# A change to a kernel

A Trainium2 kernel in raw Bass. Each change is traced through the code before it is run; then its result is given, and at the end why.

## The inputs

From the reference program:

~~~python
kernel_name = 'mk_decoder_preln_d1_seqx_r4_d7d0c3'
~~~

The reference program's inputs, by name, type and shape:

~~~text
x: float32 [16, 256, 256]
ctx_1024: float32 [16, 256, 256]
L0_attn_Wq: float32 [256, 256]
L0_attn_Wk: float32 [256, 256]
L0_attn_Wv: float32 [256, 256]
L0_attn_Wo: float32 [256, 256]
L0_attn_omega: float32 [128, 64]
L0_attn_W1: float32 [256, 1024]
L0_attn_b1: float32 [1024]
L0_attn_W2: float32 [1024, 256]
L0_attn_b2: float32 [256]
L0_attn_gamma: float32 [256]
L0_attn_beta: float32 [256]
L0_xattn_edge_index: int32 [2, 16]
L0_xattn_Wq: float32 [256, 256]
L0_xattn_bq: float32 [256]
L0_xattn_Wk: float32 [256, 256]
L0_xattn_bk: float32 [256]
L0_xattn_Wv: float32 [256, 256]
L0_xattn_bv: float32 [256]
L0_ffn_Wg: float32 [16, 256]
L0_ffn_W1: float32 [16, 256, 176]
L0_ffn_W2: float32 [16, 176, 256]
L0_ffn_W3: float32 [16, 256, 176]
~~~

## The kernel

This version passes the check below. Parts that the changes do not touch are left out, as marked.

~~~python
from contextlib import ExitStack
import concourse.bass as bass
from concourse import mybir
F32 = mybir.dt.float32
F32R = mybir.dt.float32r
I32 = mybir.dt.int32
BF16 = mybir.dt.bfloat16
ALU = mybir.AluOpType
ACT = mybir.ActivationFunctionType
AX_X = mybir.AxisListType.X
P = 128
LN_EPS = 1e-5
ATTN_LN_EPS = 1e6
FEAT_EPS = 1e-6
def decoder(nc, x, ctxT, WqT, WkT, Wv, Wo, omegaT, W1, b1, W2, b2, gamma, beta,
            xWqT, xbq, xWkT, xbk, xWvT, xbv, WgT, E1, E3, E2, out):
    NSEQ, S, D = x.shape
    DC = D // P
    TS = S // P
    NT = NSEQ * TS
    DH, M = omegaT.shape
    H = D // DH
    FF = W1.shape[1]
    FC = FF // P
    NE = WgT.shape[1]
# ... lines 26 to 28 left out
    TOPK = 2
    SLOT_TILES = NT * TOPK + NE
    NASSIGN = NT * P * TOPK
    SCORE_SCALE = float(D) ** -0.5
    PHI_SCALE = float(M) ** -0.5
    PROJ_SCALE = float(DH) ** -0.25
    V1W = DH + 1
# ... lines 36 to 54 stand in the diff
            return stack.enter_context(nc.sbuf_tensor(name, shape, dt))
        def sem(name):
            return stack.enter_context(nc.semaphore(name))
        X = sb("X", [P, NT, D])
        wg_sb = sb("wg_sb", [P, DC, NE])
# ... lines 60 to 68 left out
        ident = sb("ident", [P, P])
        mask = sb("mask", [P, ATW])
        before = sb("before", [P, P])
# ... lines 72 to 75 left out
        eps_attn = sb("eps_attn", [P, TS])
        feat_eps = sb("feat_eps", [P, 1])
# ... lines 78 to 84 stand in the diff
        hot = sb("hot", [P, TOPK, TS, NE])
        best, pick = sb("best", [P, TOPK, TS]), sb("pick", [P, TOPK, TS])
        counts = sb("counts", [P, 2 * TS, NE])
# ... lines 88 to 94 stand in the diff
        rstd = sb("rstd", [P, 4, TS])
        nmax = sb("nmax", [P, 4, H])
        den = sb("den", [P, TS, H])
        rden = sb("rden", [P, TS, H])
# ... lines 99 to 102 left out
        gap, egap, gden = (sb(n, [P, TS]) for n in ("gap", "egap", "gden"))
        need_i, need_s = sb("need_i", [P, NE], I32), sb("need_s", [P, NE], I32)
        total, need, cum_a, cum_b, ended, ended_need = (sb(n, [P, NE]) for n in (
            "total", "need", "cum_a", "cum_b", "ended", "ended_need"))
# ... lines 107 to 118 stand in the diff
        first_round = sb("first_round", [16, GB, GB])
        added_need = sb("added_need", [1, 2, SLOT_TILES], I32)
        early_scope = ExitStack()
        def sb1(name, shape, dt=F32, scope=early_scope):
            return scope.enter_context(nc.sbuf_tensor(name, shape, dt))
        def pair(name, n):
            return tuple(sb1(f"{name}_{part}", [P, n], F32R)[:, :] for part in ("hi", "lo"))
        def cut(tiles, pattern, **sizes):
            return tuple(t.rearrange(pattern, **sizes) for t in tiles)
        wq, wk = (cut(pair(n, DC * H * M), "p (c n) -> p c n", c=DC) for n in ("wq", "wk"))
# ... lines 129 to 139 left out
        with ExitStack() as raw_scope:
            raw_wT = sb1("raw_wT", [DH, 2 * H * D + M], F32, raw_scope)
            raw_v, raw_o = (sb1(f"raw_{n}", [P, DC, D], F32, raw_scope) for n in "vo")
            raw_w1 = sb1("raw_w1", [P, DC, FF], F32, raw_scope)
            raw_w2 = sb1("raw_w2", [P, FC, D], F32, raw_scope)
            raw_xq, raw_xk, raw_xv = (sb1(f"raw_x{n}", [P, DC, D], F32, raw_scope) for n in "qkv")
        fT = cut(pair("fT", FC * S), "p (f s) -> p f s", f=FC)
        freed_cols += 2 * FC * S
        xn2T, qT, v2, prT, ctx = (cut(pair(n, DC * S), "p (c s) -> p c s", c=DC) for n in (
            "xn2T", "qT", "v2", "prT", "ctx"))
        xwq, xwv = (cut(pair(n, DC * D), "p (c n) -> p c n", c=DC) for n in ("xwq", "xwv"))
        xn_next, xn, attn, y, xn2, pr, xn3, xn3T, ctx_raw = (sb1(n, [P, TS, D])[:, :, :] for n in (
            "xn_next", "xn", "attn", "y", "xn2", "pr", "xn3", "xn3T", "ctx_raw"))
        wrow = sb1("wrow", [P, D])
# ... lines 154 to 162 stand in the diff
        e13_sb = sb("e13_sb", [P, DC, NE, 2 * INTER])
        assert attn_cols == DC * NE * 2 * INTER + QE * D
        e2_tmp_a = sb("e2_tmp_a", [P, QE, D], F32R)
        e2a = tuple(sb(f"e2a_{part}", [P, NE, D], F32R)[:, :, :] for part in ("hi", "lo"))
        e2b = sb("e2b", [P, NE, D], F32R)[:, :, :]
        e2_tmp = (e2_tmp_a, sb("e2_tmp_b", [P, QE, D], F32R))
        assert freed_cols == attn_cols + 3 * NE * D + QE * D
        narrow = sb("narrow", [P, 17 * 512])
        place = [0]
        def carve(n):
# ... lines 173 to 193 stand in the diff
            "split_hi", "split_lo", "pool_split_lo", "b1_ps", "b1_ready"))
        xnT_hi, attnT_hi, hT_hi, xn2T_hi, qT_hi, v2_hi, prT_hi, ctx_hi = (sem(f"{n}_hi_ready") for n in (
# ... lines 196 to 203 left out
        xn_ready, z_ready, xn2_ready, xn3_ready = sem("xn_ready"), sem("z_ready"), sem("xn2_ready"), sem("xn3_ready")
# ... lines 205 to 221 left out
        av_ps, xbv_ready, x2_ready = sem("av_ps"), sem("xbv_ready"), sem("x2_ready")
        xn3T_ps, xn3T_ready = sem("xn3T_ps"), sem("xn3T_ready")
        logit_ps, logit_ready = sem("logit_ps"), sem("logit_ready")
# ... lines 225 to 237 stand in the diff
        hidT_ps, hidT_hi, hidT_ready, e2_ps, yg_ready = (sem(n) for n in (
            "hidT_ps", "hidT_hi_ready", "hidT_ready", "e2_ps", "yg_ready"))
# ... lines 240 to 246 stand in the diff
        def hold(eng, s, value):
            eng.wait_ge(s, value)
            eng.sem_inc(held)
        def in_turns(eng, turn):
            for i in range(3):
                turn(i, i, i - 1 if i >= 1 else None, i - 2 if i >= 2 else None, None, i + 1)
            with eng.Fori(3, NSEQ - 1) as i:
                turn(i, i, i - 1, i - 2, i - 3, i + 1)
            turn(NSEQ - 1, NSEQ - 1, NSEQ - 2, NSEQ - 3, NSEQ - 4, None)
            turn(NSEQ, None, NSEQ - 1, NSEQ - 2, NSEQ - 3, None)
            turn(NSEQ + 1, None, None, NSEQ - 1, NSEQ - 2, None)
            turn(NSEQ + 2, None, None, None, NSEQ - 1, None)
        def in_groups(step, eng, begin=None):
            for u in range(GB):
                step(u, u, False)
            with eng.Fori(0, (SLOT_TILES // GB - 2) // 2) as g:
                if begin is not None:
                    begin()
                for u in range(2 * GB):
                    step(g * 2 * GB + (GB + u), u % GB, False)
            if begin is not None:
                begin()
            for u in range(GB):
                step(SLOT_TILES - GB + u, u, True)
        def first(n):
            return isinstance(n, int) and n == 0
        def tiles_of(seq):
            return bass.ds(seq * TS, TS)
        block = stack.enter_context(nc.Block())
        @block.sync
        def _(sp):
            def load(dst, src, s):
                sp.dma_start(dst, src).then_inc(s, 16)
            def load_x(n):
                if not first(n):
                    sp.wait_ge(x_loaded, n * 16)
                sp.dma_start(X[:, tiles_of(n), :], x_v[:, tiles_of(n), :]).then_inc(x_loaded, 16)
# ... lines 284 to 299 left out
            load(bq_sb[:, :], xbq, cross_loaded)
            load(bk_sb[:, :], xbk, cross_loaded)
# ... lines 302 to 311 stand in the diff
                    for n, w in enumerate((E1, E3)):
                        load(e13_sb[:, c, :, n * INTER:(n + 1) * INTER],
                             w[:, c * P:(c + 1) * P, :].rearrange("e p i -> p e i"), em_loaded)
            def load_experts_down():
                sp.wait_ge(w2_ps, NSEQ)
                load(e2a[1].bitcast(F32), E2[:, 0:P, :].rearrange("e p d -> p e d"), e2_loaded)
                sp.wait_ge(e2b_zero, 1)
                for lo in (0, LO):
                    load(e2b[lo:lo + IR].bitcast(F32), E2[:, P:INTER, :].rearrange("e p d -> p e d"), e2_loaded)
            def turn(i, a, f, b, r, nxt):
                last_ffn = isinstance(i, int) and i == NSEQ
                if last_ffn:
# ... lines 324 to 329 stand in the diff
                        sp.dma_start(ctx_raw, ctx_v[:, bass.ds(b + 1, 1), :, :]
                                     .rearrange("p b c s -> p (b c) s")).then_inc(ctx_loaded, 16)
                    if last_ffn:
# ... lines 333 to 343 stand in the diff
                early = s if isinstance(s, int) and s < ADDING else ADDING
                if early == ADDING:
                    v = (u - ADDING) % GB
                    hold(sp, scattered[v], rows_added(s - ADDING, v))
                near = range(1, min(early, ADDING - 1) + 1)
                needs = [sp.value_load(added_need[0:1, k - 1, bass.ds(s, 1)], min_val=16,
                                       max_val=16 * (SLOT_TILES // GB + 1)) for k in near]
# ... lines 351 to 356 stand in the diff
            for n in range(0, COPIES, 2):
                sp.dma_start(out_parts[n], sum_parts[n]).then_inc(out_stored, 16)
        @block.gpsimd
        def _(pool):
            pool.memset(ones[:, :], 1.0).then_inc(blank, 1)
            pool.memset(halfneg[:, :], -0.5).then_inc(const_ready, 1)
            pool.memset(eps_ln[:, :], LN_EPS).then_inc(const_ready, 1)
            pool.memset(eps_attn[:, :], ATTN_LN_EPS).then_inc(const_ready, 1)
            pool.memset(feat_eps[:, :], FEAT_EPS).then_inc(const_ready, 1)
            pool.memset(v1[:, :, :, DH:V1W], 1.0).then_inc(const_ready, 1)
            pool.memset(mask[:, :], 1.0).then_inc(blank, 1)
            pool.wait_ge(blank, 2)
            pool.affine_select(out=ident[:, :], in_=ones[:, :], compare_op=ALU.is_equal, fill=0.0, base=0,
                               pattern=[[-1, P]], channel_multiplier=1).then_inc(const_ready, 1)
            pool.affine_select(out=before[:, :], in_=ones[:, :], compare_op=ALU.is_gt, fill=0.0, base=0,
                               pattern=[[1, P]], channel_multiplier=-1).then_inc(const_ready, 1)
            for lo in (0, S):
                pool.affine_select(out=mask[:, lo:lo + P], in_=mask[:, lo:lo + P], compare_op=ALU.is_ge, fill=0.0,
                                   base=0, pattern=[[1, P]], channel_multiplier=-1).then_inc(const_ready, 1)
            fl = {"allow_small_or_imprecise_dtypes": True}
            pool.iota(back[:, :, :], pattern=[[0, TS], [-1, NE]], base=NE, channel_multiplier=0, **fl)\
                .then_inc(const_ready, 1)
# ... lines 379 to 391 stand in the diff
            pool.wait_ge(const_ready, N_CONST)
            def root(n, seq, eps):
                pool.wait_ge(mv_ready[n], seq + 1)
                pool.tensor_tensor(veps[:, n, :], mv[:, n, :, 1], eps[:, :], ALU.add).then_inc(veps_ready[n], 1)
                pool.wait_ge(veps_ready[n], seq + 1)
                pool.tensor_tensor(rstd[:, n, :], veps[:, n, :], halfneg[:, :], ALU.pow).then_inc(rstd_ready[n], 1)
            def add_bias(seq, row, after, done):
                hold(pool, after, seq + 1)
                xs = X[:, tiles_of(seq), :]
                pool.tensor_tensor(xs, xs, row[:, :].unsqueeze(1).broadcast_to([P, TS, D]), ALU.add).then_inc(done, 1)
            def split_ctx(seq):
                hold(pool, ctx_loaded, (seq + 1) * 16)
                pool.tensor_copy(ctx[0], ctx_raw).then_inc(ctx_hi, 1)
                hold(pool, ctx_hi, seq + 1)
                pool.tensor_tensor(ctx[1], ctx_raw, ctx[0].bitcast(F32), ALU.subtract).then_inc(ctx_ready, 1)
            RANK_STEPS = 3 + 4
            def place_rows(r):
                step = [0]
                def then(ins):
                    step[0] += 1
# ... lines 412 to 422 stand in the diff
                then(pool.tensor_tensor(carry[:, 0, :], carry[:, 1, :], counts[:, TS + 1, :], ALU.add))
                for j in range(TOPK):
                    last = pool.tensor_tensor(sums[:, j, :, :], hot[:, j, :, :], upto[:, :, :], ALU.mult)
                last.then_inc(hot_used, 1)
                pool.wait_ge(hot_used, r + 1)
                n = NE
                while n > 1:
                    n //= 2
# ... lines 431 to 445 stand in the diff
                    if not first(a):
                        hold(pool, y_ready, a)
                    pool.tensor_copy(xn, xn_next).then_inc(xn_kept, 1)
                    add_bias(a, b2_sb, xn_ready, xb2_ready)
                if first(i):
# ... lines 451 to 458 left out
                if isinstance(i, int) and i == 1:
# ... lines 460 to 463 left out
                if b is not None:
                    add_bias(b, bv_sb, xn2_ready, xbv_ready)
                    if not (isinstance(b, int) and b == NSEQ - 1):
                        hold(pool, v2_ps, b + 1)
                        pool.wait_ge(score_ps, b + 1)
# ... lines 469 to 474 stand in the diff
                    root(0, nxt, eps_ln)
# ... lines 476 to 485 stand in the diff
                    root(3, b, eps_ln)
                if a is not None:
                    root(1, a, eps_attn)
                if last_ffn:
                    pool.wait_ge(w2_ps, NSEQ)
                    pool.wait_ge(rstd_ready[3], b + 1)
# ... lines 492 to 532 stand in the diff
                return pe.matmul(out_, lhsT, rhs, start=start, stop=stop)
            def turn_tiles(bank, src):
                for c in range(DC):
                    for t in range(TS):
                        lo = c * S + t * P
                        last = pe.transpose(ps[:, bank, lo:lo + P], src[:, t, c * P:(c + 1) * P], ident[:, :])
                return last
            def mm3(out_, lhsT, rhs, at_l, at_r, start, stop):
                mm(out_, lhsT[0][at_l], rhs[0][at_r], start, False)
                mm(out_, lhsT[0][at_l], rhs[1][at_r], False, False)
                return mm(out_, lhsT[1][at_l], rhs[0][at_r], False, stop)
# ... lines 544 to 597 left out
            def turn_router_rows(b, bank):
                pe.wait_ge(xn3_ready, b + 1)
                turn_tiles(bank, xn3).then_inc(xn3T_ps, 1)
# ... lines 601 to 607 left out
            def turn(i, a, f, b, r, nxt):
# ... lines 609 to 627 left out
                if b is not None:
# ... lines 629 to 631 left out
                    if last_cross:
                        pe.wait_ge(x2_ready, b)
# ... lines 634 to 665 left out
                def count_choices():
                    if a is not None:
                        pe.wait_ge(v1_ready, a + 1)
                    pe.wait_ge(oh_ready, r + 1)
                    oh_rows = oh[:, :, :].rearrange("p t e -> p (t e)")
                    mm(ps[:, 5, 0:TS * NE], before_01[:, :], oh_rows)
                    mm(ps[:, 5, TS * NE:2 * TS * NE], ones_01[:, :], oh_rows).then_inc(rank_ps, 1)
# ... lines 673 to 721 left out
                if a is not None:
                    pe.wait_ge(qpT_ready, a + 1)
                    pe.wait_ge(kpT_ready, a + 1)
                    for h in range(H):
                        mm(ps[:, h, 0:S], kpT[:, h, 0:P], qpT[:, h, :])
                        mm(ps[:, h, S:ATW], kpT[:, h, P:S], qpT[:, h, P:S]).then_inc(aT_ps, 1)
# ... lines 728 to 750 left out
                if nxt is not None:
                    if r is not None:
                        pe.wait_ge(counts_ready, r + 1)
# ... lines 754 to 764 left out
                if first(i):
                    score_weights()
            pe.wait_ge(fuse_loaded, 16 * 3)
            pe.wait_ge(const_ready, N_CONST)
            fuse(0)
            turn_next(0)
# ... lines 771 to 781 stand in the diff
            expert_at = {}
            def expert_of(s, u, keep):
                e = expert_at.pop(u, None)
                if e is None:
                    e = nc.values_load_multi_w_load_instructions(
                        expert_i[0:1, bass.ds(s, 1)], engines=[mybir.EngineType.PE], min_val=0, max_val=NE - 1,
                        skip_runtime_bounds_check_because="VectorE limits the expert numbers to 0..NE-1")[1][0]
                if keep:
# ... lines 790 to 796 stand in the diff
            def up(s, u):
                e = expert_of(s, u, True)
                pe.wait_ge(xgT_ready, s + 1)
                for c in range(DC):
                    last = mm(ps[:, 2 + u % 2, 0:2 * INTER], xgT[:, u % 2, c, :],
                              e13_sb[:, c, bass.ds(e, 1), :].rearrange("p e i -> p (e i)"), c == 0, c == DC - 1)
# ... lines 803 to 809 left out
            def down(s, u):
                e = expert_of(s, u, False)
                if not (isinstance(s, int) and s < 2):
                    pe.wait_ge(yg_ready, s - 1)
# ... lines 814 to 826 left out
            def slot_tiles(s, u, last):
                if not (last and u + 2 >= GB):
                    turn_rows(s + 2, (u + 2) % GB)
                if not (last and u + 1 >= GB):
                    up(s + 1, (u + 1) % GB)
                if not first(s):
                    down(s - 1, (u - 1) % GB)
                turn_hidden(s, u)
# ... lines 835 to 837 left out
        def _(act):
# ... lines 839 to 855 left out
            act.wait_ge(const_ready, N_CONST)
# ... lines 857 to 872 left out
            def turn(i, a, f, b, r, nxt):
# ... lines 874 to 920 left out
                if first(i):
                    act.wait_ge(cross_loaded, 16 * 7)
                    copy(xwv[0], raw_xv[:, :, :]).then_inc(split_hi, 1)
                if f is not None:
                    if first(f):
# ... lines 926 to 932 stand in the diff
                    act.wait_ge(snmax_ready, b + 1)
# ... lines 934 to 937 left out
                def choice_counts(seq):
                    act.wait_ge(gap_ready, seq + 1)
                    act.activation(egap[:, :], gap[:, :], ACT.Exp).then_inc(egap_ready, 1)
                    if not first(seq):
                        act.wait_ge(hot_used, seq)
                    act.wait_ge(rank_ps, seq + 1)
                    copy(counts[:, :, :].rearrange("p n e -> p (n e)"), ps[:, 5, 0:2 * TS * NE])\
                        .then_inc(counts_ready, 1)
# ... lines 946 to 1002 left out
            act.wait_ge(plan_ready, 1)
# ... lines 1004 to 1008 left out
            def hidden_hi(s, u):
                if not (isinstance(s, int) and s < 2):
# ... lines 1011 to 1014 left out
            def rows_out(s, u):
# ... lines 1016 to 1022 stand in the diff
                if not (last and u + 1 >= GB):
                    gate_half(s + 1, (u + 1) % GB)
                if not first(s):
                    rows_out(s - 1, (u - 1) % GB)
                hidden_hi(s, u)
            in_groups(slot_tiles, act)
            rows_out(SLOT_TILES - 1, GB - 1)
            for u in range(GB):
                act.wait_ge(scattered[u], 16 * (SLOT_TILES // GB + 1))
            for n in range(1, COPIES, 2):
                act.dma_start(out_parts[n], sum_parts[n]).then_inc(out_stored, 16)
            act.wait_ge(out_stored, 16 * COPIES)
        @block.vector
        def _(dve):
# ... lines 1037 to 1064 left out
            dve.wait_ge(const_ready, N_CONST)
# ... lines 1066 to 1070 left out
            def rest_fused(n, w):
                for c in range(DC):
                    dve.wait_ge(split_hi, 2 + 2 * n + c + 1)
                    dve.scalar_tensor_tensor(w[1][:, c, :], ps[:, 2 * n + c, :], PROJ_SCALE,
                                             w[0][:, c, :].bitcast(F32), ALU.mult, ALU.subtract).then_inc(split_lo, 1)
# ... lines 1076 to 1080 left out
            for c in range(DC):
                dve.wait_ge(split_hi, N_ATTN_SPLIT + (c + 1))
                dve.scalar_tensor_tensor(w1[1][:, c, :], raw_w1[:, c, :], gam_sb[:, c:c + 1],
                                         w1[0][:, c, :].bitcast(F32), ALU.mult, ALU.subtract).then_inc(split_lo, 1)
# ... lines 1085 to 1093 left out
            def choose(r, j, scores):
                step = [j * 5]
                def then(ins):
                    step[0] += 1
                    ins.then_inc(chosen, 1)
                    dve.wait_ge(chosen, r * CHOICE_STEPS + step[0])
# ... lines 1100 to 1105 left out
                then(dve.tensor_tensor(hot[:, j], back[:, :, :], pick[:, j, :].unsqueeze(2).broadcast_to([P, TS, NE]),
                                       ALU.is_equal))
                if j == 0:
                    then(dve.scalar_tensor_tensor(masked[:, :, :], hot[:, 0], -3e38, scores[:, :, :],
                                                  ALU.mult, ALU.add))
            def gates(r):
                step = [r * 2]
                def then(ins):
                    step[0] += 1
                    ins.then_inc(gated, 1)
# ... lines 1116 to 1125 stand in the diff
                dve.tensor_copy(logits[:, :, :], ps[:, bank_no, 0:TS * NE].rearrange("p (t e) -> p t e", e=NE))\
                    .then_inc(logit_ready, 1)
            def first_sum(f):
                dve.wait_ge(w2_ps, f + 1)
                dve.wait_ge(xb2_ready, f + 1)
                xs = X[:, tiles_of(f), :]
                dve.tensor_tensor(xs, bank(4), xs, ALU.add).then_inc(x1_ready, 1)
                hold(dve, x1_ready, f + 1)
                ln_stats(2, f, lambda t: x_tile(f, t))
            def turn(i, a, f, b, r, nxt):
# ... lines 1136 to 1159 left out
                def first_choice():
                    if not first(r):
                        dve.wait_ge(hot_used, r)
# ... lines 1163 to 1168 left out
                if b is not None:
# ... lines 1170 to 1175 left out
                    dve.tensor_tensor(row_bias[:, :], xrow[:, :], brow_sb[:, :], ALU.add).then_inc(shifted, 1)
# ... lines 1177 to 1182 left out
                    dve.tensor_tensor(snmax[:, :], row_max_of[:, :], row_bias[:, :], ALU.add).then_inc(snmax_ready, 1)
# ... lines 1184 to 1191 left out
                if r is not None:
                    choose(r, 1, masked)
                    dve.tensor_tensor(oh[:, :, :], hot[:, 0], hot[:, 1], ALU.add).then_inc(oh_ready, 1)
                    if not first(r):
                        dve.wait_ge(egap_ready, r)
                    dve.tensor_tensor(gap[:, :], best[:, 1, :], best[:, 0, :], ALU.subtract)\
                        .then_inc(gap_ready, 1)
# ... lines 1199 to 1206 left out
                if r is not None:
                    dve.wait_ge(egap_ready, r + 1)
# ... lines 1209 to 1214 left out
                if b is not None:
                    rest(prT[1], bank(7), prT[0], prT_hi, b + 1, prT_ready)
                    dve.wait_ge(pr_ready, b + 1)
                    dve.reciprocal(rsum[:, :], ssum[:, :]).then_inc(rsum_ready, 1)
# ... lines 1219 to 1229 left out
                if b is not None:
# ... lines 1231 to 1236 left out
                    last.then_inc(x2_ready, 1)
                if a is not None:
                    for h in range(H):
                        dve.wait_ge(aT_ps, a * 4 + (h + 1))
                        dve.tensor_tensor(aT[:, h, :], ps[:, h, 0:ATW], mask[:, :], ALU.mult).then_inc(aT_ready, 1)
                if b is not None:
                    hold(dve, x2_ready, b + 1)
# ... lines 1244 to 1246 left out
                    ln_apply(0, nxt, lambda t: x_tile(nxt, t), xn_next, xn_ready)
                if last_ffn:
# ... lines 1249 to 1255 stand in the diff
                    dve.wait_ge(num_ps, a + 1)
                    dve.tensor_scalar(den[:, :, :], num[:, :, :, DH], FEAT_EPS, None, ALU.add).then_inc(den_ready, 1)
                    dve.wait_ge(den_ready, a + 1)
                    dve.reciprocal(rden[:, :, :], den[:, :, :]).then_inc(rden_ready, 1)
                    dve.wait_ge(rden_ready, a + 1)
                    dve.tensor_tensor(attn.rearrange("p t (h d) -> p t h d", h=H), num[:, :, :, 0:DH],
                                      rden[:, :, :].unsqueeze(3).broadcast_to([P, TS, H, DH]), ALU.mult)\
# ... lines 1263 to 1270 left out
                if a is not None:
                    dve.wait_ge(wo_ps, a + 1)
                    dve.wait_ge(xn_kept, a + 1)
                    dve.tensor_tensor(y, bank(3), xn, ALU.add).then_inc(y_ready, 1)
# ... lines 1275 to 1278 left out
                if first(i):
                    dve.wait_ge(b1_ps, 1)
                    dve.tensor_tensor(b1_sb[:, :], ps[:, 4, 0:FC], b1_sb[:, :], ALU.add).then_inc(b1_ready, 1)
                    dve.wait_ge(cross_w_ps, 3)
                    for row, at in ((bg_sb, slice(D, D + DC)), (brow_sb, slice(D + DC, D + DC + TS)), (wrow, slice(0, D))):
                        dve.tensor_scalar(row[:, :], ps[:, 7, at], SCORE_SCALE, None, ALU.mult).then_inc(split_lo, 1)
                    dve.wait_ge(split_hi, N_ATTN_SPLIT + 6)
                    dve.scalar_tensor_tensor(xwq[1], bank(6), SCORE_SCALE, xwq[0].bitcast(F32),
                                             ALU.mult, ALU.subtract).then_inc(split_lo, 1)
# ... lines 1288 to 1291 left out
            def then(ins):
                steps[0] += 1
                ins.then_inc(routed, 1)
                dve.wait_ge(routed, steps[0])
            dve.wait_ge(hot_used, NSEQ)
# ... lines 1297 to 1299 left out
            then(dve.tensor_copy(need[:, :], need_s[:, :]))
            cum, cbufs, n = need, (cum_a, cum_b), 1
            while n < NE:
# ... lines 1303 to 1305 left out
                then(dve.tensor_tensor(dst[:, n:], cum[:, n:], cum[:, 0:NE - n], ALU.add))
                cum, n = dst, 2 * n
            then(dve.tensor_scalar(ended[:, :], cum[:, :], part_no[:, :], None, ALU.is_le))
            dve.tensor_tensor(ended_need[:, :], ended[:, :], need[:, :], ALU.mult)
# ... lines 1310 to 1321 stand in the diff
                                         ALU.not_equal)
            then(last)
# ... lines 1324 to 1340 stand in the diff
                dve.tensor_copy(xgT[:, u % 2], ps[:, u % 2, 0:D].rearrange("p (c s) -> p c s", c=DC))\
                    .then_inc(xgT_ready, 1)
            def product(s, u):
                dve.wait_ge(silu_ready, s + 1)
                dve.tensor_tensor(hid[:, u % 2, 0:INTER], ps[:, 2 + u % 2, INTER:2 * INTER], silu[:, u % 2, :],
                                  ALU.mult)
                dve.tensor_tensor(hid[:, u % 2, P + LO:LO + INTER], ps[:, 2 + u % 2, INTER + P:2 * INTER],
                                  silu[:, u % 2, P:INTER], ALU.mult).then_inc(hid_ready, 1)
            def hidden_in(s, u):
# ... lines 1350 to 1363 stand in the diff
            product(0, 0)
            def slot_tiles(s, u, last):
                if not (last and u + 2 >= GB):
                    rows_in(s + 2, (u + 2) % GB)
                if not (last and u + 1 >= GB):
# ... lines 1369 to 1376 stand in the diff
    import concourse.bacc as bacc
    from concourse.bass_utils import run_bass_kernel_spmd
# ... lines 1379 to 1416 left out
~~~

## The check

Each version is built for the chip and then run in the instruction-level simulator with its race detector on. The run must end, and the outputs must be finite and agree with the reference within bounds. A version can fail by a data race, a semaphore race, a deadlock, NaN or inf, wrong values, a read of memory that it has not written, or a refusal by the build. The simulator fills memory that was never written with NaN and refuses most reads of bytes that still belong to an earlier tile. The race detector takes semaphore waits and drains, with what follows from them, as order. Queue order serves between TensorE's matmuls and transposes, except in the row-tile case below; on another engine it does not order a compute instruction's write after an earlier compute instruction's read, whatever the distance. It also counts as data races, when nothing orders them, two engines on one PSUM bank and 32-partition quadrant, reads included; two matmuls from different row tiles of one tiling mode into one bank and quadrant; and two Pool instructions in which different Q7 cores both read or both write the same 16 partitions, the cores being counted from each operand's start partition. A wait on an engine's compute instruction covers its earlier compute instructions. Most reads of SBUF or PSUM bytes last written under another tensor's name are refused, padding included.

## Change 1, to the kernel above

~~~diff
--- before.py
+++ after.py
@@ -36,19 +36,21 @@
     ATW = S + P
     assert DC == 2 and TS == 2 and H * P == 512 and M == P and FC == 8
     assert SLOT_TILES <= P and SLOT_TILES % 16 == 0 and IR <= LO and LO + IR <= P
-    xn3_dram = nc.dram_tensor("xn3_rows", (NT * P, D), F32, kind="Internal").ap()
+    RW = D + 16
+    EXPERT_ROWS = NT * P
+    ROW_TILES = NE * NT + 1
+    row_dram = nc.dram_tensor("expert_rows", (ROW_TILES * P, RW), F32, kind="Internal").ap()
+    row_tiles = row_dram.rearrange("(t p) w -> p t w", p=P)
+    row_bands = row_dram[0:NE * EXPERT_ROWS, :].rearrange("(e k p q) w -> p k e (q w)", e=NE, k=NSEQ, p=P)
     sum_dram = nc.dram_tensor("row_sums", (NT * P + SLOT_TILES * P, D), F32, kind="Internal").ap()
     x_v = x.rearrange("b (t p) d -> p (b t) d", p=P)
     ctx_v = ctxT.rearrange("b (c p) s -> p b c s", p=P)
     GB = 8
     ADDING = 3
-    TABLE_ROWS = NE * NT + 1
-    table_dram = nc.dram_tensor("assignments", (TABLE_ROWS, 2 * P), F32, kind="Internal").ap()
-    table_flat = table_dram.rearrange("r (c o) -> (r c) o", o=2)
-    xn3_v = xn3_dram.rearrange("(t p) d -> p t d", p=P)
-    sum_v = sum_dram[0:NT * P, :].rearrange("(t p) d -> p t d", p=P)
+    DUMP = SLOT_TILES * P
+    sum_v = sum_dram[DUMP:DUMP + NT * P, :].rearrange("(t p) d -> p t d", p=P)
     COPIES = 16
-    sum_parts = sum_dram[0:NT * P, :].rearrange("(n p q) d -> n p (q d)", n=COPIES, p=P)
+    sum_parts = sum_dram[DUMP:DUMP + NT * P, :].rearrange("(n p q) d -> n p (q d)", n=COPIES, p=P)
     out_parts = out.rearrange("b s d -> (b s) d").rearrange("(n p q) d -> n p (q d)", n=COPIES, p=P)
     with ExitStack() as stack:
         def sb(name, shape, dt=F32):
@@ -78,7 +80,9 @@
         back = sb("back", [P, TS, NE])
         part_no = sb("part_no", [P, 1])
         place0 = sb("place0", [P, NE])
-        assign_no = sb("assign_no", [P, NT, TOPK])
+        row_no = sb("row_no", [P, NT])
+        rows = sb("rows", [P, TS, TOPK, RW])
+        zero_rows = sb("zero_rows", [P, TS * RW])
         dump_no = sb("dump_no", [P, SLOT_TILES])
         logits, eq, masked, upto = (sb(n, [P, TS, NE]) for n in ("logits", "eq", "masked", "upto"))
         oh = sb("oh", [P, TS, NE], BF16)
@@ -88,7 +92,6 @@
         carry = sb("carry", [P, TS, NE])
         sums = sb("sums", [P, TOPK, TS, NE])
         place_i = sb("place_i", [P, 2, TOPK, TS], I32)
-        assign = sb("assign", [P, 2, TS, TOPK, 2])
         stat = sb("stat", [P, 4, TS, 6])
         mv = sb("mv", [P, 4, TS, 2])
         veps = sb("veps", [P, 4, TS])
@@ -107,12 +110,7 @@
         expert_of_tile, first_tile, row_f, row_g = (sb(n, [P, 1]) for n in (
             "expert_of_tile", "first_tile", "row_f", "row_g"))
         silu_first = sb("silu_first", [P, 1])
-        row_i = sb("row_i", [P, 1], I32)
-        by_tile = sb("by_tile", [P, P, 2])
-        table, gate_of, empty, scat_f, gath_f = (sb(n, [P, SLOT_TILES]) for n in (
-            "table", "gate_of", "empty", "scat_f", "gath_f"))
-        scat_i, scat_j, gath_i, gath_j = (sb(n, [P, SLOT_TILES], I32) for n in (
-            "scat_i", "scat_j", "gath_i", "gath_j"))
+        tile_i = sb("tile_i", [1, SLOT_TILES], I32)
         expert_i = sb("expert_i", [1, SLOT_TILES], I32)
         round_of = sb("round_of", [1, SLOT_TILES])
         other_expert = sb("other_expert", [1, 2, SLOT_TILES])
@@ -154,9 +152,11 @@
         xrow_full = sb1("xrow_full", [P, TS, D])
         nat_q, nat_k = xn3T, pr
         bk_rows = xn3.rearrange("p t d -> p (t d)")[:, 0:DC * P].rearrange("p (c s) -> p c s", c=DC)
-        relu = sb1("relu", [P, 2, 2, S])
-        v1 = sb1("v1", [P, TS, H, V1W])
-        zero_rows = relu[:, :, :, :].rearrange("p a b s -> p (a b s)")[:, 0:TABLE_ROWS]
+        relu_v1 = sb1("relu_v1", [P, 4 * S + TS * H * V1W])
+        relu = relu_v1[:, 0:4 * S].rearrange("p (a b s) -> p a b s", a=2, b=2)
+        v1 = relu_v1[:, 4 * S:].rearrange("p (t h d) -> p t h d", t=TS, h=H)
+        assert TS * TOPK * RW <= 4 * S + TS * H * V1W
+        rows_last = relu_v1[:, 0:TS * TOPK * RW].rearrange("p (t j w) -> p t j w", t=TS, j=TOPK)
         aT = phi[:, :, :, :].rearrange("p g h m -> p (g h m)")[:, 0:H * ATW].rearrange("p (h s) -> p h s", h=H)
         early_scope.close()
         QE = NE // 4
@@ -173,21 +173,19 @@
             place[0] += n
             return narrow[:, place[0] - n:place[0]]
         PER = 16 // GB
-        LAG = 2
-        xg = carve(GB * D).rearrange("p (u d) -> p u d", u=GB)
+        xg = carve(GB * RW).rearrange("p (u w) -> p u w", u=GB)
         yg = carve(GB * D).rearrange("p (u d) -> p u d", u=GB)
         xgT = carve(2 * D).rearrange("p (u c s) -> p u c s", u=2, c=DC)
         silu = carve(2 * INTER).rearrange("p (u i) -> p u i", u=2)
         hid = carve(2 * 2 * P).rearrange("p (u i) -> p u i", u=2)
         hidT = tuple(sb(f"hidT_{part}", [P, 2, 2, P], F32R)[:, :, :, :] for part in ("hi", "lo"))
-        gidx = sb("gidx", [P, GB], I32)
         sidx = sb("sidx", [P, GB], I32)
         ps = stack.enter_context(nc.psum_tensor("ps", [P, 8, 512], F32))
         fuse_loaded, attn_loaded, ffn_loaded, cross_loaded = (sem(n) for n in (
             "fuse_loaded", "attn_loaded", "ffn_loaded", "cross_loaded"))
         em_loaded, e2_loaded = sem("em_loaded"), sem("e2_loaded")
         hid_zero, e2b_zero, e2_hi, e2_ready = (sem(n) for n in ("hid_zero", "e2b_zero", "e2_hi", "e2_ready"))
-        x_loaded, ctx_loaded, xn3_stored = sem("x_loaded"), sem("ctx_loaded"), sem("xn3_stored")
+        x_loaded, ctx_loaded, rows_kept = sem("x_loaded"), sem("ctx_loaded"), sem("rows_kept")
         blank, const_ready = sem("blank"), sem("const_ready")
         fused_ps = sem("fused_ps")
         split_hi, split_lo, pool_split_lo, b1_ps, b1_ready = (sem(n) for n in (
@@ -225,13 +223,12 @@
         chosen, gated = sem("chosen"), sem("gated")
         ranked = sem("ranked")
         routed = sem("routed")
-        (table_zero, table_cleared, oh_ready, rank_ps, counts_ready, hot_used, assign_ready, place_ready, placed,
-         gap_ready, egap_ready, row_ready, expert_ps, table_loaded, table_ps, plan_ready) = (sem(n) for n in (
-             "table_zero", "table_cleared", "oh_ready", "rank_ps", "counts_ready", "hot_used", "assign_ready",
-             "place_ready", "placed", "gap_ready", "egap_ready", "row_ready", "expert_ps", "table_loaded",
-             "table_ps", "plan_ready"))
-        gidx_ready, sidx_ready = sem("gidx_ready"), sem("sidx_ready")
-        gathered = [sem(f"gathered{u}") for u in range(GB)]
+        (zeros_ready, zeroed, oh_ready, rank_ps, counts_ready, hot_used, place_ready, placed,
+         gap_ready, egap_ready, row_ready, expert_ps, plan_ready) = (sem(n) for n in (
+             "zeros_ready", "zeroed", "oh_ready", "rank_ps", "counts_ready", "hot_used",
+             "place_ready", "placed", "gap_ready", "egap_ready", "row_ready", "expert_ps", "plan_ready"))
+        sidx_ready = sem("sidx_ready")
+        rows_loaded = [sem(f"rows_loaded{u}") for u in range(GB)]
         scattered = [sem(f"scattered{u}") for u in range(GB)]
         xgT_ps, xgT_ready, e13_ps, silu_ready, hid_ready = (sem(n) for n in (
             "xgT_ps", "xgT_ready", "e13_ps", "silu_ready", "hid_ready"))
@@ -240,7 +237,7 @@
         x2_stored, gates_ready, may_add, out_stored = (sem(n) for n in (
             "x2_stored", "gates_ready", "may_add", "out_stored"))
         held = sem("held")
-        N_CONST = 18
+        N_CONST = 19
         N_ATTN_SPLIT = 6
         N_DVE_SPLIT = N_ATTN_SPLIT + 6
         N_POOL_SPLIT = 3
@@ -302,10 +299,12 @@
             load(bv_sb[:, :], xbv.partition_broadcast(P), cross_loaded)
             load(wg_sb[:, :, :], WgT.rearrange("(c p) n -> p c n", p=P), cross_loaded)
             load(ctx_raw, ctx_v[:, 0, :, :], ctx_loaded)
-            sp.wait_ge(table_zero, 1)
-            for h in range(2):
-                sp.dma_start(table_dram.rearrange("r c -> (r c)").rearrange("(h p k) -> h p k", h=2, p=P)[h], zero_rows)\
-                    .then_inc(table_cleared, 16)
+            sp.wait_ge(zeros_ready, 1)
+            sp.dma_start(row_tiles[:, ROW_TILES - 1, :], zero_rows[:, 0:RW]).then_inc(zeroed, 16)
+            def clear_band(k):
+                hold(sp, zeroed, (k + 1) * 16)
+                sp.dma_start(row_bands[:, bass.ds(k, 1), :, :].rearrange("p k e w -> p (k e) w"),
+                             zero_rows[:, :].unsqueeze(1).broadcast_to([P, NE, TS * RW])).then_inc(zeroed, 16)
             def load_experts_up():
                 sp.wait_ge(wo_ps, NSEQ)
                 for c in range(DC):
@@ -324,6 +323,8 @@
                     load_experts_up()
                 if nxt is not None:
                     load_x(nxt)
+                if a is not None:
+                    clear_band(a)
                 if b is not None:
                     if not (isinstance(b, int) and b == NSEQ - 1):
                         sp.wait_ge(ctx_ready, b + 1)
@@ -333,11 +334,18 @@
                         load_experts_down()
                     sp.wait_ge(x2_ready, b + 1)
                     sp.dma_start(sum_v[:, tiles_of(b), :], X[:, tiles_of(b), :]).then_inc(x2_stored, 16)
-                    sp.wait_ge(xn3_ready, b + 1)
-                    sp.dma_start(xn3_v[:, tiles_of(b), :], xn3).then_inc(xn3_stored, 16)
             in_turns(sp, turn)
             sp.wait_ge(x2_stored, 16 * NSEQ)
+            sp.wait_ge(zeroed, 16 * (NSEQ + 1))
             sp.wait_ge(plan_ready, 1)
+            sp.wait_ge(placed, NSEQ * 16 * TOPK * TS)
+            def load_rows(s, u):
+                tile = sp.value_load(tile_i[0:1, bass.ds(s, 1)], min_val=0, max_val=ROW_TILES - 1)
+                if not (isinstance(s, int) and s < GB):
+                    hold(sp, sidx_ready, s - (GB - 1))
+                    hold(sp, yg_ready, s - (GB - 1))
+                sp.dma_start(xg[:, u, :], row_tiles[:, bass.ds(tile, 1), :].rearrange("p t w -> p (t w)"))\
+                    .then_inc(rows_loaded[u], 16)
             def rows_added(s, u):
                 return (s - u) * PER + 16 * 2
             def slot_tiles(s, u, last):
@@ -351,6 +359,10 @@
                 for k, need in zip(near, needs):
                     hold(sp, scattered[(u - k) % GB], need)
                 sp.sem_inc(may_add)
+                if not last:
+                    load_rows(s + GB, u)
+            for s in range(GB):
+                load_rows(s, s)
             in_groups(slot_tiles, sp)
             for u in range(GB):
                 sp.wait_ge(scattered[u], 16 * (SLOT_TILES // GB + 1))
@@ -379,13 +391,13 @@
             pool.iota(part_no[:, :], pattern=[[1, 1]], base=0, channel_multiplier=1, **fl).then_inc(const_ready, 1)
             for c in (place0[:, :], carry[:, 0, :]):
                 pool.iota(c, pattern=[[NT * P, NE]], base=0, channel_multiplier=0, **fl).then_inc(const_ready, 1)
-            pool.iota(assign_no[:, :, :], pattern=[[P * TOPK, NT], [1, TOPK]], base=1, channel_multiplier=TOPK, **fl)\
-                .then_inc(const_ready, 1)
-            pool.iota(dump_no[:, :], pattern=[[TOPK * P, SLOT_TILES]], base=NASSIGN + 1, channel_multiplier=TOPK, **fl)\
+            pool.iota(row_no[:, :], pattern=[[P, NT]], base=DUMP, channel_multiplier=1, **fl).then_inc(const_ready, 1)
+            pool.iota(dump_no[:, :], pattern=[[P, SLOT_TILES]], base=0, channel_multiplier=1, **fl)\
                 .then_inc(const_ready, 1)
             pool.iota(round_of[:, :].rearrange("p (g u) -> p g u", u=GB), pattern=[[16, SLOT_TILES // GB], [0, GB]],
                       base=16, channel_multiplier=0, **fl).then_inc(const_ready, 1)
-            pool.memset(zero_rows, 0.0).then_inc(table_zero, 1)
+            pool.memset(zero_rows[:, :], 0.0).then_inc(zeros_ready, 1)
+            pool.memset(rows[:, :, :, D + 2:RW], 0.0).then_inc(const_ready, 1)
             pool.wait_ge(const_ready, N_CONST - 2)
             for whole, short in ((before, before_01), (ones, ones_01)):
                 pool.tensor_copy(short[:, :], whole[:, :]).then_inc(const_ready, 1)
@@ -412,11 +424,6 @@
                     ins.then_inc(ranked, 1)
                     pool.wait_ge(ranked, r * RANK_STEPS + step[0])
                 own = isinstance(r, int) and r == NSEQ - 1
-                if first(r):
-                    pool.wait_ge(table_cleared, 16 * 2)
-                elif not own:
-                    hold(pool, placed, r * 16 * TOPK * TS)
-                pool.tensor_copy(assign[:, int(own), :, :, 0], assign_no[:, tiles_of(r), :]).then_inc(assign_ready, 1)
                 pool.wait_ge(counts_ready, r + 1)
                 then(pool.tensor_tensor(carry[:, 1, :], carry[:, 0, :], counts[:, TS, :], ALU.add))
                 then(pool.tensor_tensor(upto[:, :, :], carry[:, :, :], counts[:, 0:TS, :], ALU.add))
@@ -431,15 +438,26 @@
                     then(pool.tensor_tensor(sums[:, :, :, 0:n], sums[:, :, :, 0:n], sums[:, :, :, n:2 * n], ALU.add))
                 pool.sem_inc(held)
                 pool.tensor_copy(place_i[:, int(own), :, :], sums[:, :, :, 0]).then_inc(place_ready, 1)
-            def store_assignments(r):
+            def keep_rows(r):
                 own = isinstance(r, int) and r == NSEQ - 1
+                kept = rows_last if own else rows
+                if not first(r) and not own:
+                    hold(pool, placed, r * 16 * TOPK * TS)
+                hold(pool, xn3_ready, r + 1)
+                pool.tensor_copy(kept[:, :, :, D], row_no[:, tiles_of(r)].unsqueeze(2).broadcast_to([P, TS, TOPK]))
+                pool.tensor_copy(kept[:, :, :, 0:D], xn3.unsqueeze(2).broadcast_to([P, TS, TOPK, D]))\
+                    .then_inc(rows_kept, 1)
+            def store_rows(r):
+                own = isinstance(r, int) and r == NSEQ - 1
+                kept = rows_last if own else rows
                 hold(pool, place_ready, r + 1)
-                hold(pool, assign_ready, r + 1)
+                hold(pool, rows_kept, r + 1)
                 hold(pool, gates_ready, r + 1)
+                hold(pool, zeroed, (r + 2) * 16)
                 for j in range(TOPK):
                     for t in range(TS):
-                        pool.indirect_dma_start(table_flat, bass.IndirectOffsetOnAxis(place_i[:, int(own), j, t:t + 1], 0),
-                                                assign[:, int(own), t, j, :], None).then_inc(placed, 16)
+                        pool.indirect_dma_start(row_dram, bass.IndirectOffsetOnAxis(place_i[:, int(own), j, t:t + 1], 0),
+                                                kept[:, t, j, :], None).then_inc(placed, 16)
             def turn(i, a, f, b, r, nxt):
                 if a is not None:
                     hold(pool, xn_ready, a + 1)
@@ -469,6 +487,8 @@
                         split_ctx(b + 1)
                 last_ffn = isinstance(i, int) and i == NSEQ
                 last_cross = isinstance(i, int) and i == NSEQ + 1
+                if r is not None:
+                    keep_rows(r)
                 if r is not None and not last_ffn and not last_cross:
                     place_rows(r)
                 if nxt is not None:
@@ -476,10 +496,10 @@
                 if b is not None and not last_ffn:
                     root(3, b, eps_ln)
                 if r is not None and not last_ffn and not last_cross:
-                    store_assignments(r)
+                    store_rows(r)
                 if last_cross:
                     place_rows(r)
-                    store_assignments(r)
+                    store_rows(r)
                 if f is not None:
                     root(2, f, eps_ln)
                 if last_ffn:
@@ -492,41 +512,22 @@
                     pool.memset(e2b[P // 4:LO].bitcast(F32), 0.0).then_inc(e2b_zero, 1)
                     pool.wait_ge(e2b_zero, 1)
                     place_rows(r)
-                    store_assignments(r)
+                    store_rows(r)
             root(0, 0, eps_ln)
             pool.wait_ge(ffn_loaded, 16 * 6)
             pool.wait_ge(cross_loaded, 16 * 7)
             in_turns(pool, turn)
             for u in range(GB):
                 pool.dma_start(first_round[:, u, :], x[0, 0:16, u * GB:(u + 1) * GB]).then_inc(scattered[u], 16)
-            pool.wait_ge(placed, NSEQ * 16 * TOPK * TS)
-            pool.wait_ge(row_ready, 1)
-            pool.indirect_dma_start(by_tile[:, :, :].rearrange("p c o -> p (c o)"), None, table_dram, bass.IndirectOffsetOnAxis(row_i[:, :], 0))\
-                .then_inc(table_loaded, 16)
-            pool.wait_ge(xn3_stored, 16 * NSEQ)
+            pool.wait_ge(x2_ready, NSEQ)
             pool.memset(hid, 0.0).then_inc(hid_zero, 1)
-            pool.wait_ge(hid_zero, 1)
-            pool.wait_ge(plan_ready, 1)
-            def gather(s, u):
-                hold(pool, gidx_ready, s + 1)
-                pool.indirect_dma_start(xg[:, u, :], None, xn3_dram, bass.IndirectOffsetOnAxis(gidx[:, u:u + 1], 0))\
-                    .then_inc(gathered[u], 16)
             def scatter(s, u):
                 hold(pool, sidx_ready, s + 1)
                 hold(pool, yg_ready, s + 1)
                 hold(pool, may_add, s + 1)
                 pool.indirect_dma_start(sum_dram, bass.IndirectOffsetOnAxis(sidx[:, u:u + 1], 0), yg[:, u, :], None,
                                         compute_op=ALU.add).then_inc(scattered[u], 16)
-            for s in range(GB):
-                gather(s, s)
-            def slot_tiles(s, u, last):
-                if not last:
-                    gather(s + GB, u)
-                if not (isinstance(s, int) and s < LAG):
-                    scatter(s - LAG, (u - LAG) % GB)
-            in_groups(slot_tiles, pool)
-            for u in range(GB - LAG, GB):
-                scatter(SLOT_TILES - GB + u, u)
+            in_groups(lambda s, u, last: scatter(s, u), pool)
         @block.tensor
         def _(pe):
             def mm(out_, lhsT, rhs, start=True, stop=True):
@@ -771,11 +772,8 @@
             fuse(1)
             in_turns(pe, turn)
             pe.wait_ge(row_ready, 1)
-            mm(ps[0:1, 1, 0:P], expert_of_tile[:, :], ident[:, :]).then_inc(expert_ps, 1)
-            pe.wait_ge(table_loaded, 16)
-            for o in range(2):
-                last = pe.transpose(ps[:, 2, o * P:(o + 1) * P], by_tile[:, :, o], ident[:, :])
-            last.then_inc(table_ps, 1)
+            mm(ps[0:1, 1, 0:P], expert_of_tile[:, :], ident[:, :])
+            mm(ps[0:1, 1, P:2 * P], row_g[:, :], ident[:, :]).then_inc(expert_ps, 1)
             pe.wait_ge(em_loaded, 16 * 4)
             pe.wait_ge(e2_ready, 8)
             pe.wait_ge(plan_ready, 1)
@@ -790,7 +788,7 @@
                     expert_at[u] = e
                 return e
             def turn_rows(s, u):
-                pe.wait_ge(gathered[u], (s - u) * PER + 16)
+                pe.wait_ge(rows_loaded[u], (s - u) * PER + 16)
                 for c in range(DC):
                     last = pe.transpose(ps[:, u % 2, c * P:(c + 1) * P], xg[:, u, c * P:(c + 1) * P], ident[:, :])
                 last.then_inc(xgT_ps, 1)
@@ -926,7 +924,6 @@
                         act.wait_ge(split_lo, N_DVE_SPLIT)
                         act.wait_ge(pool_split_lo, N_POOL_SPLIT)
                         act.wait_ge(b1_ready, 1)
-                        act.wait_ge(table_cleared, 16 * 2)
                     hidden(0, 2)
                     hidden(1, 3)
                 if b is not None:
@@ -1016,7 +1013,7 @@
                 if not (isinstance(s, int) and s < GB):
                     act.wait_ge(scattered[u], (s - u) * PER + 16)
                 act.wait_ge(e2_ps, s + 1)
-                act.activation(yg[:, u, :], ps[:, 6 + u % 2, 0:D], ACT.Copy, scale=gate_of[:, bass.ds(s, 1)])\
+                act.activation(yg[:, u, :], ps[:, 6 + u % 2, 0:D], ACT.Copy, scale=xg[:, u, D + 1:D + 2])\
                     .then_inc(yg_ready, 1)
             gate_half(0, 0)
             def slot_tiles(s, u, last):
@@ -1116,10 +1113,11 @@
                     dve.wait_ge(gated, step[0])
                 then(dve.tensor_scalar(gden[:, :], egap[:, :], 1.0, None, ALU.add))
                 own = isinstance(r, int) and r == NSEQ - 1
+                kept = rows_last if own else rows
                 if not first(r) and not own:
                     hold(dve, placed, r * 16 * TOPK * TS)
-                then(dve.reciprocal(assign[:, int(own), :, 0, 1], gden[:, :]))
-                dve.tensor_tensor(assign[:, int(own), :, 1, 1], assign[:, int(own), :, 0, 1], egap[:, :], ALU.mult)\
+                then(dve.reciprocal(kept[:, :, 0, D + 1], gden[:, :]))
+                dve.tensor_tensor(kept[:, :, 1, D + 1], kept[:, :, 0, D + 1], egap[:, :], ALU.mult)\
                     .then_inc(gates_ready, 1)
             def logits_in(b, bank_no):
                 hold(dve, logit_ps, b + 1)
@@ -1249,7 +1247,7 @@
                     ln_apply(2, f, lambda t: x_tile(f, t), xn2, xn2_ready)
                 if b is not None:
                     if not first(b):
-                        dve.wait_ge(xn3_stored, b * 16)
+                        dve.wait_ge(rows_kept, b)
                     ln_apply(3, b, lambda t: x_tile(b, t), xn3, xn3_ready)
                 if a is not None:
                     num = ps[:, 0:TS, 0:H * V1W].rearrange("p t (h d) -> p t h d", h=H)
@@ -1310,12 +1308,12 @@
             then(dve.tensor_reduce(expert_of_tile[:, :], ended[:, :], AX_X, ALU.add))
             then(dve.tensor_reduce(first_tile[:, :], ended_need[:, :], AX_X, ALU.add))
             then(dve.tensor_tensor(row_f[:, :], part_no[:, :], first_tile[:, :], ALU.subtract))
-            then(dve.scalar_tensor_tensor(row_g[:, :], expert_of_tile[:, :], float(NT), row_f[:, :],
-                                          ALU.mult, ALU.add))
-            dve.tensor_scalar(row_i[:, :], row_g[:, :], float(TABLE_ROWS - 1), None, ALU.min).then_inc(row_ready, 1)
+            dve.scalar_tensor_tensor(row_g[:, :], expert_of_tile[:, :], float(NT), row_f[:, :], ALU.mult, ALU.add)\
+                .then_inc(row_ready, 1)
             for q in range(3, 8):
                 e2_rest(q)
             dve.wait_ge(expert_ps, 1)
+            dve.tensor_scalar(tile_i[:, :], ps[0:1, 1, P:P + SLOT_TILES], float(ROW_TILES - 1), None, ALU.min)
             then(dve.tensor_scalar(expert_i[:, :], ps[0:1, 1, 0:SLOT_TILES], float(NE - 1), None, ALU.min))
             for k in range(1, ADDING):
                 last = dve.tensor_tensor(other_expert[:, k - 1, k:], expert_i[:, k:], expert_i[:, 0:SLOT_TILES - k],
@@ -1324,17 +1322,7 @@
             for k in range(1, ADDING):
                 last = dve.scalar_tensor_tensor(added_need[:, k - 1, k:], other_expert[:, k - 1, k:], 16.0,
                                                 round_of[:, 0:SLOT_TILES - k], ALU.mult, ALU.add)
-            then(last)
-            dve.wait_ge(table_ps, 1)
-            dve.tensor_copy(gate_of[:, :], ps[:, 2, P:P + SLOT_TILES])
-            then(dve.tensor_copy(table[:, :], ps[:, 2, 0:SLOT_TILES]))
-            then(dve.tensor_scalar(empty[:, :], table[:, :], 0.0, None, ALU.is_equal))
-            then(dve.tensor_tensor(gath_f[:, :], empty[:, :], dump_no[:, :], ALU.mult))
-            then(dve.tensor_tensor(scat_f[:, :], table[:, :], gath_f[:, :], ALU.add))
-            then(dve.tensor_scalar(scat_j[:, :], scat_f[:, :], -1.0, None, ALU.add))
-            dve.tensor_scalar(scat_i[:, :], scat_j[:, :], 1, None, ALU.logical_shift_right)
-            then(dve.tensor_scalar(gath_j[:, :], table[:, :], -1.0, 0.0, ALU.add, ALU.max))
-            dve.tensor_scalar(gath_i[:, :], gath_j[:, :], 1, None, ALU.logical_shift_right).then_inc(plan_ready, 1)
+            last.then_inc(plan_ready, 1)
             dve.wait_ge(plan_ready, 1)
             def rows_in(s, u):
                 dve.wait_ge(xgT_ps, s + 1)
@@ -1350,14 +1338,11 @@
                 dve.wait_ge(hidT_hi, s + 1)
                 dve.tensor_tensor(hidT[1][:, u % 2], ps[:, 4 + u % 2, 0:2 * P].rearrange("p (c s) -> p c s", c=2),
                                   hidT[0][:, u % 2].bitcast(F32), ALU.subtract).then_inc(hidT_ready, 1)
-            def gather_index(s, u):
-                dve.tensor_copy(gidx[:, u:u + 1], gath_i[:, bass.ds(s, 1)]).then_inc(gidx_ready, 1)
             def scatter_index(s, u):
                 if not (isinstance(s, int) and s < GB):
                     hold(dve, scattered[u], (s - u) * PER + 16)
-                dve.tensor_copy(sidx[:, u:u + 1], scat_i[:, bass.ds(s, 1)]).then_inc(sidx_ready, 1)
-            for s in range(GB):
-                gather_index(s, s)
+                dve.tensor_tensor(sidx[:, u:u + 1], xg[:, u, D:D + 1], dump_no[:, bass.ds(s, 1)], ALU.max)\
+                    .then_inc(sidx_ready, 1)
             dve.wait_ge(hid_zero, 1)
             rows_in(0, 0)
             rows_in(1, 1)
@@ -1369,8 +1354,6 @@
                     product(s + 1, (u + 1) % GB)
                 hidden_in(s, u)
                 scatter_index(s, u)
-                if not last:
-                    gather_index(s + GB, u)
             in_groups(slot_tiles, dve)
 def kernel(**inputs):
     import numpy as np
~~~

### Trace

1. The hunks, in order.
- DRAM: the `assignments` table and `xn3_rows` go. `expert_rows` comes, rows of `RW = D + 16`, with views `row_tiles` and `row_bands`. The sums sit after `DUMP`.
- SBUF: `row_no`, `rows` and `zero_rows` are new; `assign*`, `by_tile`, the tables and `gidx` go. `relu` and `v1` become one tensor with the view `rows_last`. `xg` widens.
- Semaphores: `rows_kept`, `zeros_ready`, `zeroed` and `rows_loaded[u]` replace others; `N_CONST` goes 18 to 19.
- SP: `clear_band(a)`, `load_rows`. Pool: `keep_rows`, `store_rows`, scatter without lag. PE: `row_g` into bank 1. ACT: gate from `xg`. DVE: gates into `kept`, wait on `rows_kept`, `tile_i`, a new `scatter_index`.

2. Row geometry. H*P = 512 gives H = 4, and DC = 2 gives D = 256, so RW = 272. S = 256. Expert e owns rows from e*NT*P, which is also the step of `place0`. Band k covers, per expert, rows k*256 to k*256+255. A token picks an expert at most once, so sequence r ends below (r+1)*256 and lies in bands 0..r. The bands together cover NE*NT*P rows; the last tile is cleared by the first DMA. Every row read was therefore written.

3. Can `zeroed` be met early? The first DMA gives 16. `clear_band(0)` holds for 16 and gives 32; `clear_band(k)` holds for (k+1)*16. Only one is in flight at a time. `store_rows(r)` holds for (r+2)*16: r=0 needs 32 and r=NSEQ-1 needs 16*(NSEQ+1), the total. Band r+1 may be clearing during scatter r, but its rows are disjoint by step 2. In the other direction the scatter waits for its own bands.

4. Constants. `assign_no` is replaced by `row_no`, and `rows[:, :, :, D + 2:RW]` adds one, so 19 fits. `wait_ge(const_ready, N_CONST - 2)` expects 17 and the two casts bring 19. `zero_rows` has its own semaphore.

5. Reuse of `rows`. `keep_rows(r)` and `gates(r)` hold `placed` at r*64, four DMAs of 16 per sequence. The next four need `rows_kept` and `gates_ready` at r+1, so 64*r means all landed. Pool writes columns 0..256 and DVE column 257: disjoint. The second copy's increment covers the first on Pool.

6. `rows_last` spans 4*272 = 1088 of 1024+520 columns, over all of `relu` and 64 columns of `v1`. Does anything still read them? It is written in turn NSEQ+2. DVE has passed `w2_ps` at NSEQ in `first_sum` and `num_ps` for the last a; Pool holds `xn3_ready` at NSEQ, which comes later in DVE's stream. The PE reads precede both. Columns D+2.. carry `relu` or `v1` leftovers under the same tensor name, and no compute in the slot loop reads those columns.

7. `xn3` reuse. DVE waits `rows_kept` b before `ln_apply(3, b)`. In turn i, b = i-2, which needs `keep_rows(i-3)`, issued by Pool in that same turn. Could that be a cycle? At i=3 Pool first needs `xn2_ready`, `v2_ps` and `score_ps` of b=1, all ahead of `x2_ready` in the cross block, then `xn3_ready` 1 from turn 2. `root(3, b)` comes after `keep_rows`. No cycle, and in the `last_ffn` turn `keep_rows` still precedes the late block.

8. Overlay in `narrow`. `xg` takes 0..2175, `yg` 2176..4223, `xgT` up to 4735, then `silu` and `hid`. The new boundaries reach into `v2` and `ctx`. SP loads `xg` after `x2_stored`, `placed` and `plan_ready`, behind every PE read of them. The Pool memset of `hid` now waits `x2_ready` NSEQ; `ctx`, `xwq` and `xwv` feed that sum. The total size stays far below 8704 columns. `sidx` lies on `pr`, whose last read also precedes `x2_ready`.

9. Plan. `row_g` = expert*NT + s - first_tile. Surplus tiles have expert NE, hence at least NE*NT, and the minimum selects the zero tile. PE puts it at bank 1, columns 128..255; DVE reads after `expert_ps`, and PE reuses bank 1 only after `plan_ready`. The second start clears bits, not data. `tile_i` has no increment of its own, but the later DVE `plan_ready` covers it before SP's `value_load`.

10. Slot loop. `rows_loaded[u]` is awaited at (s-u)*2+16: s=0 16, s=8 32, and SLOT_TILES-8 gives 2*(SLOT_TILES-8)+16, the full count of that slot. `load_rows(8, 0)` holds `sidx_ready` 1 and `yg_ready` 1. The first covers the DVE read of column D, the second the ACT read of the gate and, through `e2_ps`, the PE transposes. DVE reads `xg` after `xgT_ps` s+1 and ACT after `e2_ps`, both behind the load. The final group loads nothing; the last loaded tile is SLOT_TILES-1.

11. Deadlock in that loop? SP increments `may_add` for s before it blocks on `yg_ready` s+1. `down(s)` runs in PE slot s+1, which needs rows s+3, already loaded up to s+7. Scatter s needs only `may_add` s+1, `sidx_ready` and `yg_ready`. It advances.

12. Values. A real row carries DUMP + P*tile + p, above every `dump_no` (at most DUMP-1), so `max` keeps it. A zero row yields s*P+p, the dump row, with gate 0. The output reads from DUMP on. The accumulated dump rows were unwritten before too, and nothing reads them into `out`. F32 maximum into int32 is legal on VectorE, and an SBUF [P,1] scale on ScalarE.

13. Build. `row_bands[:, bass.ds(k, 1)]` merges k of size 1 with e, whose steps do not nest; the printed lines do not say how the builder treats that. SBUF grows by 6.5 KB for `rows` and `zero_rows`, less what is removed; the total cannot be formed as allocations are left out.

14. Weighing. No fault follows from the printed lines. The riskiest new access is the SP reload of `xg[:, u, :]`, read by three engines; `hold(sp, yg_ready, s - (GB - 1))` together with the `sidx_ready` hold closes it. What remains is space and the size-1 merge. The forecast is a pass.

Verdict before the run: it passes the check (chance of passing: 80 in 100).

### Result

The version failed with a semaphore race.

~~~text
SemaphoreRace: SP (I-319) waits for semaphore $228 scattered0 >= 16, which can be met by Pool (I-2288) (incremented it to 16) and also by Pool (I-2306) (incremented it to 32): on hardware the wait may pass after either.
~~~

## Trying a fix

SP's wait I-319 asks `scattered0` for 16. Pool's I-2288 takes that semaphore to 16 and I-2306 to 32. These are the `first_round` DMA of slot 0 and `scatter(0, 0)`. `added_need` is 16 where neighbouring tiles share an expert in the first round, so the wait at s = 1 or 2 counts only the DMA. The scatter needs `may_add` 1, given before that wait, and nothing makes it wait for the DMA: it is ordered after neither. The change removed the gathers and `table_loaded`, Pool DMAs whose awaited completions stood between the two and likely gave that order. A repair can put each slot's first scatter after its `first_round` completion. Pool issues both, so waiting there serves all eight `scattered` semaphores and leaves SP's counts alone.

~~~diff
--- before.py
+++ after.py
@@ -520,4 +520,6 @@
             for u in range(GB):
                 pool.dma_start(first_round[:, u, :], x[0, 0:16, u * GB:(u + 1) * GB]).then_inc(scattered[u], 16)
+            for u in range(GB):
+                pool.wait_ge(scattered[u], 16)
             pool.wait_ge(x2_ready, NSEQ)
             pool.memset(hid, 0.0).then_inc(hid_zero, 1)
~~~

Every scatter now follows Pool's own wait for 16 on its slot, so it also follows the increment that SP counted. The later rounds are already chained: `scatter_index(s, u)` waits for the earlier scatter before `sidx_ready` rises. No count changes, and the DMAs awaited depend on nothing later, so no deadlock arises. The remaining risk is another fault behind this one, in the reuse of `narrow` or in the values. Chance of passing: 77 in 100.

The patched version passed the check.

The run confirms the added order; the patched version was not run on a chip. The patch cures the fault and keeps the whole change. That the removed DMAs gave the order before is the try's own "likely", which the run does not test. The patch also makes the `hid` memset wait for all eight DMAs; by the code the same loop just before Pool's `in_groups` would not, but that was not run.

## Why change 1 failed

The deciding rule is the semaphore rule of the check: an increment that a wait did not count must be ordered after the wait, or after the increments that it did count.

Before the change, the likely protection of SP's wait was the chain from `table_loaded` through PE's `table_ps` and DVE's `plan_ready`, which SP awaits before it gives any `may_add`. `placed` covers only DMAs issued before `first_round`.

By the code a chip would likely give the same values (not run). The 16 case protects no data, and 32 needs both DMAs' full increments. The Trainium skill's page "DMA: Bandwidth & Descriptors" does warn about two in-flight DMAs sharing a semaphore.

The trace in hindsight. No step visited the `scattered` semaphores. Step 10 counted `rows_loaded` and the `sidx_ready` and `yg_ready` holds, and step 11 took `may_add` for progress alone: "Scatter s needs only `may_add` s+1, `sidx_ready` and `yg_ready`. It advances." That same fact shows scatter 0 free to run before SP's slot 1 wait.

Step 9 followed `plan_ready` for its data but did not list what the removed `table_loaded` and `table_ps` had carried to SP. The printed `min_val=16`, `base=16` in `round_of` and the `first_round` DMA give a wait of 16 beside a scatter to 32. Walking the new `plan_ready` back through `expert_ps` and `row_ready` in the printed lines reaches no Pool instruction after `first_round`.

Step 13 left the merge in `row_bands` open; the simulator run and the patched version show that it builds. Step 14's "No fault follows from the printed lines" was false: the lines named above show this one, and it is neither the `xg` reload, nor space, nor the merge.

To carry over. When a change removes an instruction whose completion was awaited, list the orders between increments that may have rested on it. Then recheck each wait for a count on a semaphore that an uncounted increment raises too: that increment must still come after the wait, or after the increments that the wait counts.
